# Split first input load, last residual add moved to VectorE, and finer-grained MLP waits and operation order

A Trainium2 kernel in raw Bass, reviewed for correctness before it was run.

## The reference

~~~python
import numpy as np
import jax
import jax.numpy as jnp
def _softmax(x, axis=-1):
    return jax.nn.softmax(x, axis=axis)
def _gelu(x):
    return jax.nn.gelu(x, approximate=True)
def _silu(x):
    return jax.nn.silu(x)
def _sigmoid(x):
    return jax.nn.sigmoid(x)
def _layernorm(x, axis=-1, eps=1e-05):
    m = jnp.mean(x, axis=axis, keepdims=True)
    v = jnp.var(x, axis=axis, keepdims=True)
    return (x - m) / jnp.sqrt(v + eps)
def _scatter_add(tgt, idx, src, axis=0):
    return tgt.at[idx].add(src)
def _segment_sum(src, seg, n):
    return jax.ops.segment_sum(src, seg, n)
kernel_name = 'mk_sandwich_d1_jaxref_r8_2f93e9'
def setup_inputs(seed: int=0):
    np.random.seed(seed)
    _w = jnp.asarray
    def _L0_attn_setup():
        import math
        import jax, jax.numpy as jnp
        import numpy as np
        N_HEAD = 16
        key = jax.random.key(seed)
        k1, k2, k3, k4 = jax.random.split(key, 4)
        B, T, C, R = (4, 256, 128, 64)
        std = 0.02
        return {'hidden_states': jax.random.normal(k1, (B, T, C), dtype=jnp.float32), 'W_basis': jax.random.normal(k2, (R, C), dtype=jnp.float32) * std, 'W_v': jax.random.normal(k3, (C, C), dtype=jnp.float32) * std, 'b_v': jnp.zeros((C,), dtype=jnp.float32), 'W_o': jax.random.normal(k4, (C, C), dtype=jnp.float32) * std, 'b_o': jnp.zeros((C,), dtype=jnp.float32)}
    _L0_attn_in = _L0_attn_setup()
    def _L0_ffn_setup():
        import jax, jax.numpy as jnp
        import numpy as np
        D_IN, D_HID = (128, 512)
        def _ternary(key, shape):
            return jax.random.randint(key, shape, -1, 2).astype(jnp.float32)
        def _tlin(x, w, s):
            return jnp.einsum('bsi,oi->bso', x, w) * s
        key = jax.random.key(seed)
        ks = jax.random.split(key, 12)
        inv = lambda fan: 1.0 / np.sqrt(fan).astype(np.float32)
        return {'x': jax.random.normal(ks[0], (4, 256, D_IN), dtype=jnp.float32), 'w1_w': _ternary(ks[1], (D_HID, D_IN)), 'w1_s': jax.random.uniform(ks[2], (D_HID,), dtype=jnp.float32) * inv(D_IN), 'w2_w': _ternary(ks[3], (D_HID, D_IN)), 'w2_s': jax.random.uniform(ks[4], (D_HID,), dtype=jnp.float32) * inv(D_IN), 'h1_w': _ternary(ks[5], (D_HID, D_HID)), 'h1_s': jax.random.uniform(ks[6], (D_HID,), dtype=jnp.float32) * inv(D_HID), 'h2_w': _ternary(ks[7], (D_HID, D_HID)), 'h2_s': jax.random.uniform(ks[8], (D_HID,), dtype=jnp.float32) * inv(D_HID), 'w3_w': _ternary(ks[9], (D_IN, D_HID)), 'w3_s': jax.random.uniform(ks[10], (D_IN,), dtype=jnp.float32) * inv(D_HID)}
    _L0_ffn_in = _L0_ffn_setup()
    _d = {'L0_attn_hidden_states': _L0_attn_in['hidden_states'], 'L0_attn_W_basis': _L0_attn_in['W_basis'], 'L0_attn_W_v': _L0_attn_in['W_v'], 'L0_attn_b_v': _L0_attn_in['b_v'], 'L0_attn_W_o': _L0_attn_in['W_o'], 'L0_attn_b_o': _L0_attn_in['b_o'], 'L0_ffn_w1_w': _L0_ffn_in['w1_w'], 'L0_ffn_w1_s': _L0_ffn_in['w1_s'], 'L0_ffn_w2_w': _L0_ffn_in['w2_w'], 'L0_ffn_w2_s': _L0_ffn_in['w2_s'], 'L0_ffn_h1_w': _L0_ffn_in['h1_w'], 'L0_ffn_h1_s': _L0_ffn_in['h1_s'], 'L0_ffn_h2_w': _L0_ffn_in['h2_w'], 'L0_ffn_h2_s': _L0_ffn_in['h2_s'], 'L0_ffn_w3_w': _L0_ffn_in['w3_w'], 'L0_ffn_w3_s': _L0_ffn_in['w3_s']}
    _x0 = _d['L0_attn_hidden_states']
    _d['L0_attn_hidden_states'] = jax.random.normal(jax.random.fold_in(jax.random.key(seed), 1), (8, 1024, 128), dtype=_x0.dtype)
    del _x0
    return _d
def reference(L0_attn_hidden_states, L0_attn_W_basis, L0_attn_W_v, L0_attn_b_v, L0_attn_W_o, L0_attn_b_o, L0_ffn_w1_w, L0_ffn_w1_s, L0_ffn_w2_w, L0_ffn_w2_s, L0_ffn_h1_w, L0_ffn_h1_s, L0_ffn_h2_w, L0_ffn_h2_s, L0_ffn_w3_w, L0_ffn_w3_s):
    def _L0_attn_ref(hidden_states, W_basis, W_v, b_v, W_o, b_o):
        import math
        import jax, jax.numpy as jnp
        import numpy as np
        N_HEAD = 16
        B, T, C = hidden_states.shape
        nh = N_HEAD
        hd = C // nh
        R = W_basis.shape[0]
        latent = hidden_states @ W_basis.T
        v = hidden_states @ W_v.T + b_v
        v = v.reshape(B, T, nh, hd).transpose(0, 2, 1, 3)
        scores = jnp.einsum('bqr,bkr->bqk', latent, latent) * (1.0 / math.sqrt(R))
        causal = jnp.tril(jnp.ones((T, T), dtype=bool))
        scores = jnp.where(causal[None, :, :], scores, -jnp.inf)
        att = jax.nn.softmax(scores, axis=-1)
        y = jnp.einsum('bqk,bhkd->bhqd', att, v)
        y = y.transpose(0, 2, 1, 3).reshape(B, T, C)
        out = y @ W_o.T + b_o
        return out
    def _L0_ffn_ref(x, w1_w, w1_s, w2_w, w2_s, h1_w, h1_s, h2_w, h2_s, w3_w, w3_s):
        import jax, jax.numpy as jnp
        import numpy as np
        D_IN, D_HID = (128, 512)
        def _ternary(key, shape):
            return jax.random.randint(key, shape, -1, 2).astype(jnp.float32)
        def _tlin(x, w, s):
            return jnp.einsum('bsi,oi->bso', x, w) * s
        h = jax.nn.silu(_tlin(x, w1_w, w1_s)) * _tlin(x, w2_w, w2_s)
        h = jax.nn.gelu(_tlin(h, h1_w, h1_s), approximate=False)
        h = jax.nn.gelu(_tlin(h, h2_w, h2_s), approximate=False)
        return _tlin(h, w3_w, w3_s)
    x = L0_attn_hidden_states
    x = x + _layernorm(_L0_attn_ref(_layernorm(x, axis=-1), L0_attn_W_basis, L0_attn_W_v, L0_attn_b_v, L0_attn_W_o, L0_attn_b_o), axis=-1)
    x = x + _layernorm(_L0_ffn_ref(_layernorm(x, axis=-1), L0_ffn_w1_w, L0_ffn_w1_s, L0_ffn_w2_w, L0_ffn_w2_s, L0_ffn_h1_w, L0_ffn_h1_s, L0_ffn_h2_w, L0_ffn_h2_s, L0_ffn_w3_w, L0_ffn_w3_s), axis=-1)
    return x
_drawn_inputs = setup_inputs
def setup_inputs(seed=0):
    import zlib
    import numpy as np
    out = dict(_drawn_inputs(seed))
    spreads = {'L0_attn_b_v': (0.0, 0.1), 'L0_attn_b_o': (0.0, 0.1)}
    factors = {}
    for name, (base, spread) in spreads.items():
        noise = np.random.default_rng([zlib.crc32(name.encode()), seed]).standard_normal(out[name].shape)
        drawn = base * np.exp(spread * noise) if base else spread * noise
        out[name] = jnp.asarray(drawn.astype(out[name].dtype))
    for name, factor in factors.items():
        out[name] = (out[name] * factor).astype(out[name].dtype)
    return out
~~~

## The kernel before

This version passed the check below.

Parts that the change does not touch are left out, as marked.

~~~python
from contextlib import ExitStack
import concourse.bass as bass
from concourse import mybir
F32 = mybir.dt.float32
F32R = mybir.dt.float32r
BF16 = mybir.dt.bfloat16
I32 = mybir.dt.int32
U32 = mybir.dt.uint32
ALU = mybir.AluOpType
ACT = mybir.ActivationFunctionType
AX_X = mybir.AxisListType.X
P = 128
BANK = 512
EPS = 1e-5
NEG = -3.0e38
def layer_kernel(nc, x, w_basis_dup_t, w_v, w_o_t, b_v, b_o, w_mlp_t, s_mlp, s_down, out):
    T = x.shape[1]
    B = x.shape[0]
    C = x.shape[2]
    R = w_basis_dup_t.shape[1] // 2
    HID = w_mlp_t.shape[1]
    KC = HID // P
    NT = T // P
    HALVES = T // BANK
    G = B * T // BANK
    GT = BANK // P
    SCALE = float(R) ** -0.5
# ... lines 28 to 30 left out
    NCH = len(chunks)
# ... lines 32 to 36 left out
    NMX = len(max_chunks)
    W1, W2, WH1, WH2, W3 = 0, 1, 2, 2 + KC, 2 + 2 * KC
    WK = W3 + 1
    W_STEP = 3
    w_late = range(W_STEP * (B // 2 - 1), WK)
    assert w_mlp_t.shape[0] == WK * P and KC * C == HID
    with ExitStack() as ctx:
        def sb(name, shape, dt=F32, scope=ctx):
            return scope.enter_context(nc.sbuf_tensor(name, shape, dt))
        def sem(name):
            return ctx.enter_context(nc.semaphore(name))
# ... lines 48 to 77 left out
        with ExitStack() as one:
# ... lines 79 to 95 left out
            row_max = sb("row_max", [P, 2, NT], F32, one)
        with ExitStack() as two:
            gate = sb("gate", [P, 2, BANK], F32, two)
            h1_full = sb("h1_full", [P, KC, BANK], F32, two)
# ... lines 100 to 107 left out
            yt = sb("yt", [P, BANK], F32, two)
            y_ln = sb("y_ln", [P, GT, C], F32, two)
        with ExitStack() as one:
            ps = lambda name, shape: one.enter_context(nc.psum_tensor(name, shape, F32))
            ps_prep = ps("ps_prep", [P, 2, BANK])
            ps_max = ps("ps_max", [P, 2, BANK])
            ps_s = ps("ps_s", [P, 2, BANK])
            ps_o = ps("ps_o", [P, 2, BANK])
        with ExitStack() as two:
            ps = lambda name, shape: two.enter_context(nc.psum_tensor(name, shape, F32))
            ps_t = ps("ps_t", [P, GT, P])
            ps_y = ps("ps_y", [P, GT, P])
            ps_g = ps("ps_g", [P, 2, BANK])
            ps_u = ps("ps_u", [P, 2, BANK])
            ps_h = ps("ps_h", [P, 2, BANK])
        consts_ready = sem("consts_ready")
        w_attn_loaded = sem("w_attn_loaded")
        w_mlp_loaded = sem("w_mlp_loaded")
        s_loaded = sem("s_loaded")
        x_loaded = sem("x_loaded")
        out_stored = sem("out_stored")
        setup_pe = sem("setup_pe")
        setup_dve = sem("setup_dve")
        pool_step = sem("pool_step")
        w_hi_ready = sem("w_hi_ready")
        w_lo_ready = sem("w_lo_ready")
        flag_step = sem("flag_step")
        ln1_step = sem("ln1_step")
        ln1_var = sem("ln1_var")
        ln1_rstd = sem("ln1_rstd")
        ln1_ready = sem("ln1_ready")
        xn_ready = sem("xn_ready")
        xn_dve_ready = sem("xn_dve_ready")
        t_done = sem("t_done")
        xt_ready = sem("xt_ready")
# ... lines 143 to 160 left out
        o_ln_ready = sem("o_ln_ready")
        x1_ready = sem("x1_ready")
        both_step = sem("both_step")
        both_var = sem("both_var")
# ... lines 165 to 173 left out
        h1_hi_ready = sem("h1_hi_ready")
        h1_ready = sem("h1_ready")
        h2_done = sem("h2_done")
        h2_act = sem("h2_act")
        h2_hi_ready = sem("h2_hi_ready")
        h2_ready = sem("h2_ready")
        h3_done = sem("h3_done")
        h3_act = sem("h3_act")
        h3_hi_ready = sem("h3_hi_ready")
        h3_ready = sem("h3_ready")
        y_done = sem("y_done")
        yt_ready = sem("yt_ready")
        y_back = sem("y_back")
        y_ln_ready = sem("y_ln_ready")
        out_ready = sem("out_ready")
        class Steps:
            def __init__(self, eng, semaphore, base):
                self.eng, self.sem, self.value = eng, semaphore, base
            def then(self, ins):
                ins.then_inc(self.sem, 1)
                self.value = self.value + 1
                self.eng.wait_ge(self.sem, self.value)
        def aggregate(v, steps, stats, mean, var, d, eps):
            n = C // 2
            v.tensor_tensor(mean, stats[:, :, 1], stats[:, :, 4], ALU.add)
            steps.then(v.tensor_tensor(d, stats[:, :, 1], stats[:, :, 4], ALU.subtract))
            v.tensor_scalar(mean, mean, 0.5, None, ALU.mult)
            v.scalar_tensor_tensor(out=var, in0=stats[:, :, 2], scalar=2 * n * eps,
                                   in1=stats[:, :, 5], op0=ALU.add, op1=ALU.add)
            steps.then(v.scalar_tensor_tensor(out=d, in0=d, scalar=0.25, in1=d, op0=ALU.mult, op1=ALU.mult))
            return v.scalar_tensor_tensor(out=var, in0=var, scalar=0.5 / n, in1=d,
                                          op0=ALU.mult, op1=ALU.add)
        AGGREGATE_STEPS = 2
        x_cols, y_cols = slice(0, GT), slice(GT, 2 * GT)
        LN1_STEPS = 2 + AGGREGATE_STEPS
        POST_STEPS = 1 + AGGREGATE_STEPS + 1
        BOTH_STEPS = 1 + AGGREGATE_STEPS
        block = ctx.enter_context(nc.Block())
        @block.sync
        def _(sp):
            xr = x.rearrange("b (t p) c -> b p t c", p=P)
            def load_x(b, b_dram):
                sp.dma_start(x_sb[:, bass.ts(b, NT), :], xr[b_dram]).then_inc(x_loaded, 16)
            load_x(0, 0)
            for dst, src in ((w_basis[:], w_basis_dup_t), (w_v_sb[:], w_v), (w_o_sb[:], w_o_t),
                             (b_v_col[:], b_v), (b_o_bc[:], b_o.to_broadcast([P, C]))):
                sp.dma_start(dst, src).then_inc(w_attn_loaded, 16)
            for b in range(1, B):
                sp.wait_ge(x_loaded, 16 * b)
                load_x(b, b)
                if b == 2:
                    sp.dma_start(w_raw[:], w_mlp_t.rearrange("(k p) n -> p k n", p=P)).then_inc(w_mlp_loaded, 16)
            sp.dma_start(scales[:], s_mlp).then_inc(s_loaded, 16)
            sp.dma_start(s_down_col[:], s_down).then_inc(s_loaded, 16)
            outr = out.rearrange("b (h t p) c -> (b h) p t c", p=P, t=GT)
            with sp.Fori(0, G) as g:
                sp.wait_ge(out_ready, g + 1)
                sp.dma_start(outr[bass.ds(g, 1)].rearrange("g p t c -> (g p) t c"),
                             x_sb[:, bass.ts(g, GT), :]).then_inc(out_stored, 16)
            sp.wait_ge(out_stored, 16 * G)
        @block.gpsimd
        def _(pool):
            st = Steps(pool, pool_step, 0)
            st.then(pool.memset(ident[:], 0.0))
            st.then(pool.affine_select(out=ident[:], in_=ident[:], compare_op=ALU.not_equal, fill=1.0,
                                       base=0, pattern=[[-1, P]], channel_multiplier=1))
            st.then(pool.tensor_copy(ident_bf[:], ident[:]))
            st.then(pool.memset(mask_q[:], 0.0))
            st.then(pool.affine_select(out=mask_q[:], in_=mask_q[:], compare_op=ALU.is_ge, fill=NEG,
                                       base=0, pattern=[[-1, P]], channel_multiplier=1))
            st.then(pool.memset(mask_k[:], 0.0))
            st.then(pool.affine_select(out=mask_k[:], in_=mask_k[:], compare_op=ALU.is_ge, fill=NEG,
                                       base=0, pattern=[[1, P]], channel_multiplier=-1))
            st.then(pool.memset(ones[:], 1.0))
            for p in range(2):
# ... lines 249 to 251 left out
            def copy_hm(b, p):
                for h in range(HALVES):
                    s = slice(h * BANK, (h + 1) * BANK)
                    pool.wait_ge(hi_ready, HALVES * b + h + 1)
                    pool.tensor_tensor(lat_hm[p][0:R, s], lat_hh[p][0:R, s].bitcast(F32),
                                       ones[0:R, 0:1].to_broadcast([R, BANK]),
# ... lines 258 to 264 left out
            def add_x1(b):
                pool.wait_ge(o_ln_ready, b + 1)
                xs = x_sb[:, bass.ts(b, NT), :]
                pool.tensor_tensor(xs, xs, o_ln[:], ALU.add).then_inc(x1_ready, 1)
            def rstd_both(n, cols=slice(None)):
                pool.wait_ge(both_var, n + 1)
                pool.tensor_tensor(ln_rstd[:, cols], ln_var[:, cols], minus_half[:, cols],
                                   ALU.pow).then_inc(both_ready, 1)
            def lo_weights(k):
                pool.wait_ge(w_hi_ready, k + 1)
                w = bass.ds(k, 1)
                pool.tensor_tensor(w_lo[:, w], w_raw[:, w], w_hi[:, w].bitcast(F32),
                                   ALU.subtract).then_inc(w_lo_ready, 1)
# ... lines 278 to 281 left out
            def step(b, p, weights=(), first=False, last=False):
                if not first:
                    rstd_post(b - 1)
                copy_hm(b + 1, 1 - p)
                for k in weights:
                    lo_weights(k)
                if last:
                    rstd_both(0)
                else:
                    rstd1(b + 2)
                if not first:
                    add_x1(b - 1)
            step(0, 0, [0, 1], first=True)
            step(1, 1, [2])
            with pool.Fori(1, B // 2 - 1) as i:
                step(2 * i, 0, [W_STEP * i, W_STEP * i + 1])
                step(2 * i + 1, 1, [W_STEP * i + 2])
            step(B - 2, 0, w_late, last=True)
            rstd_post(B - 2)
            add_x1(B - 2)
            def add_y(g):
                pool.wait_ge(y_ln_ready, g + 1)
                xs = x_sb[:, bass.ts(g, GT), :]
                pool.tensor_tensor(xs, xs, y_ln[:], ALU.add).then_inc(out_ready, 1)
            rstd_both(1, x_cols)
            rstd_post(B - 1)
            rstd_both(2, x_cols)
            add_x1(B - 1)
            with pool.Fori(2, G - 2) as g:
                rstd_both(g + 1)
                add_y(g - 2)
            for g in range(G - 2, G + 2):
                rstd_both(g + 1, y_cols)
                add_y(g - 2)
        @block.scalar
        def _(act):
            def normalise(b, h, halves=1):
                if h == 0:
                    act.wait_ge(ln1_ready, b + 1)
                for t in half_tiles[h]:
                    ins = act.activation(xn[:, t, :], x_sb[:, bass.ds(b * NT + t, 1), :],
                                         ACT.Identity, bias=ln_bias[:, t:t + 1], scale=ln_rstd[:, t:t + 1])
                ins.then_inc(xn_ready, halves)
            def copy_xt(b):
                for h in range(HALVES):
                    act.wait_ge(t_done, HALVES * b + h + 1)
                    act.copy(xt[:, h * BANK:(h + 1) * BANK], ps_prep[:, h, :]).then_inc(xt_ready, 1)
            def round_lat(b, p, h):
                act.wait_ge(lat_done, HALVES * b + h + 1)
                act.copy(lat_hh[p][:, h * BANK:(h + 1) * BANK], ps_prep[:, h, :]).then_inc(hi_ready, 1)
            def exp(b, j):
# ... lines 333 to 341 left out
            def copy_max_row(b, p, bank):
                for h in range(HALVES):
                    act.wait_ge(max_row_done, HALVES * b + h + 1)
                    act.mul(lat_hm[p][R:R + 1, h * BANK:(h + 1) * BANK], bank[R:R + 1, h, :],
                            -1.0).then_inc(max_row_ready, 1)
            def hi_weights(k):
                act.wait_ge(w_mlp_loaded, 16)
                w = bass.ds(k, 1)
                act.copy(w_hi[:, w], w_raw[:, w]).then_inc(w_hi_ready, 1)
            def round_xt(g):
                act.wait_ge(t2_done, g + 1)
                act.copy(xt_hi[:, 0, :], ps_t[:].rearrange("p t c -> p (t c)")).then_inc(xt2_hi_ready, 1)
            def step(b, p, first=False, reuse=True, prep=True, norm=True, weights=()):
                if prep and not first:
                    copy_xt(b + 1)
                exp(b, 0)
                if prep and not first:
                    round_lat(b + 1, 1 - p, 0)
                exp(b, 1)
# ... lines 361 to 413 left out
            def gelu2(g, c):
                act.wait_ge(h2_done, KC * g + c + 1)
                if c >= 2:
                    act.wait_ge(h2_ready, KC * g + c - 1)
                act.activation(h2_full[:, c % 2, :], ps_h[:, c % 2, :], ACT.Gelu,
                               scale=scales[:, 2, c:c + 1]).then_inc(h2_act, 1)
            def hi_h2(g, c):
                act.wait_ge(h2_act, KC * g + c + 1)
                act.copy(h2_hi[:, c, :], h2_full[:, c % 2, :]).then_inc(h2_hi_ready, 1)
            def gelu3(g, c):
                act.wait_ge(h3_done, KC * g + c + 1)
                if c >= 2:
                    act.wait_ge(h3_ready, KC * g + c - 1)
# ... lines 427 to 433 left out
                act.activation(yt[:], ps_y[:].rearrange("p t n -> p (t n)"), ACT.Copy,
                               scale=s_down_col[:, 0:1]).then_inc(yt_ready, 1)
            def mlp_step(g, has_t=True, has_3=True, has_y=True, last_o=False):
                silu(g, 0)
                silu(g, 1)
                if last_o:
                    copy_o(B - 1, 1, NT - 3)
                if has_3:
                    hi_h2(g - 1, KC - 1)
                if has_y:
                    scale_y(g - 2)
                hi_h1(g, 0)
                silu(g, 2)
                hi_h1(g, 1)
                silu(g, 3)
                hi_h1(g, 2)
                if last_o:
                    copy_o(B - 1, 1, NT - 2)
                if has_3:
                    gelu3(g - 1, 0)
                hi_h1(g, 3)
                if last_o:
                    copy_o(B - 1, 1, NT - 1)
                if has_3:
                    gelu3(g - 1, 1)
                    hi_h3(g - 1, 0)
                if has_t:
                    round_xt(g + 1)
                if has_3:
                    hi_h3(g - 1, 1)
                    for c in range(2, KC):
                        gelu3(g - 1, c)
                        hi_h3(g - 1, c)
                for c in range(KC):
                    gelu2(g, c)
                    if c < KC - 1:
                        hi_h2(g, c)
            act.wait_ge(s_loaded, 32)
            mlp_step(0, has_3=False, has_y=False, last_o=True)
            mlp_step(1, has_y=False)
            with act.Fori(2, G - 1) as g:
                mlp_step(g)
            mlp_step(G - 1, has_t=False)
            hi_h2(G - 1, KC - 1)
            scale_y(G - 2)
            for c in range(KC):
                gelu3(G - 1, c)
                hi_h3(G - 1, c)
            scale_y(G - 1)
        @block.vector
        def _(v):
            def setup():
                v.wait_ge(w_attn_loaded, 80)
                v.tensor_copy(b_v_bc[:], b_v_col[:].to_broadcast([P, P])).then_inc(setup_dve, 1)
                v.wait_ge(setup_pe, 1)
                v.tensor_copy(w_vo[:], ps_prep[:, 0, 0:P]).then_inc(setup_dve, 1)
                v.wait_ge(setup_pe, 2)
                v.tensor_tensor(b_vo_bc[:], ps_prep[:, 1, 0:P], b_o_bc[:], ALU.add).then_inc(setup_dve, 1)
            def ln1_stats(b, half):
                if half == 0:
                    v.wait_ge(x_loaded, 16 * (b + 1))
                for t in half_tiles[half]:
                    ins = v.bn_stats(bn[:, t, :], x_sb[:, bass.ds(b * NT + t, 1), :])
                ins.then_inc(ln1_step, 1)
            def ln1_variance(b):
                v.wait_ge(ln1_step, LN1_STEPS * b + 2)
                aggregate(v, Steps(v, ln1_step, LN1_STEPS * b + 2), bn[:], ln_mean[:], ln_var[:],
                          ln_t[:], EPS).then_inc(ln1_var, 1)
            def ln1_scale(b):
                v.wait_ge(ln1_rstd, b + 1)
                v.scalar_tensor_tensor(out=ln_bias[:], in0=ln_mean[:], scalar=-1.0, in1=ln_rstd[:],
                                       op0=ALU.mult, op1=ALU.mult).then_inc(ln1_ready, 1)
            def lo_lat(b, p):
                for h in range(HALVES):
                    s = slice(h * BANK, (h + 1) * BANK)
                    v.wait_ge(hi_ready, HALVES * b + h + 1)
                    v.tensor_copy(lat_hl[p][0:R, s], lat_hh[p][0:R, s])
                    v.tensor_tensor(lat_hl[p][R:P, s], ps_prep[R:P, h, :],
# ... lines 512 to 514 left out
            def bias_values(b, p, h):
                v.wait_ge(val_done, HALVES * b + h + 1)
                n = BANK // P
                v.tensor_tensor(values[p][:, h * n:(h + 1) * n, 0:C],
                                ps_prep[:, h, :].rearrange("p (t c) -> p t c", c=C),
                                b_vo_bc[:].unsqueeze(1).to_broadcast([P, n, C]),
                                ALU.add).then_inc(val_ready, 1)
            def take_max(b, n):
                t, k, width = max_chunks[n]
# ... lines 524 to 536 left out
            def post_variance(b, p, ins):
# ... lines 538 to 542 left out
                st.then(aggregate(v, st, post_bn[:], post_mean[:], post_v[:], post_t[:], 0.0))
                v.tensor_tensor(post_v[:], post_v[:], post_r2[:], ALU.add).then_inc(post_var, 1)
            def post_normalise(b, p, tiles):
                for t in tiles:
# ... lines 547 to 550 left out
            def prep_step(b, p, first=False, last=False):
# ... lines 552 to 584 left out
                post_stats(b, p, range(5, NT - 2))
            def x1_stats(g, first):
                for t in range(GT):
                    ins = v.bn_stats(bn[:, first + t, :], x_sb[:, bass.ds(g * GT + t, 1), :])
                return ins
            def both_variance(n, ins, cols=slice(None)):
                st = Steps(v, both_step, BOTH_STEPS * n)
                st.then(ins)
# ... lines 593 to 605 left out
            def gate_h1(g, c):
                v.wait_ge(gate_ready, KC * g + c + 1)
                v.wait_ge(u_done, KC * g + c + 1)
                v.scalar_tensor_tensor(out=h1_full[:, c, :], in0=ps_u[:, c % 2, :],
                                       scalar=scales[:, 1, c:c + 1], in1=gate[:, c % 2, :],
                                       op0=ALU.mult, op1=ALU.mult).then_inc(gated, 1)
            def lo_h1(g, c):
                v.wait_ge(h1_hi_ready, KC * g + c + 1)
                v.tensor_tensor(h1_lo[:, c, :], h1_full[:, c, :], h1_hi[:, c, :].bitcast(F32),
                                ALU.subtract).then_inc(h1_ready, 1)
            def lo_h2(g, c):
                v.wait_ge(h2_hi_ready, KC * g + c + 1)
                v.tensor_tensor(h2_lo[:, c, :], h2_full[:, c % 2, :], h2_hi[:, c, :].bitcast(F32),
                                ALU.subtract).then_inc(h2_ready, 1)
            def lo_h3(g, c):
                v.wait_ge(h3_hi_ready, KC * g + c + 1)
                v.tensor_tensor(h3_lo[:, c, :], h3_full[:, c % 2, :], h3_hi[:, c, :].bitcast(F32),
                                ALU.subtract).then_inc(h3_ready, 1)
            def y_stats(g):
                v.wait_ge(y_back, g + 1)
                for t in range(GT):
                    ins = v.bn_stats(bn[:, GT + t, :], ps_y[:, t, :])
                return ins
            def normalise_y(g, first=False):
                if not first:
                    v.wait_ge(out_ready, g)
                for t in range(GT):
                    a = GT + t
                    ins = v.tensor_scalar(y_ln[:, t, :], ps_y[:, t, :], ln_mean[:, a:a + 1],
                                          ln_rstd[:, a:a + 1], ALU.subtract, ALU.mult)
                ins.then_inc(y_ln_ready, 1)
            def mlp_step(g, has_x=True, has_t=True, has_3=True, has_y=True, first_y=False,
                         wait_x1=False, post=()):
                gate_h1(g, 0)
                gate_h1(g, 1)
                if has_3:
                    lo_h2(g - 1, KC - 1)
                lo_h1(g, 0)
                gate_h1(g, 2)
                lo_h1(g, 1)
                gate_h1(g, 3)
                if has_3 and has_x:
                    if wait_x1:
                        v.wait_ge(x1_ready, B)
                    ins = x1_stats(g + 2, 0)
                lo_h1(g, 2)
                if has_y:
                    ins = y_stats(g - 2)
                if not has_3:
                    lo_h1(g, 3)
                    ins = x1_stats(g + 2, 0)
                cols = slice(None) if has_x and has_y else x_cols if has_x else y_cols
                both_variance(g + 1, ins, cols)
                if has_3:
                    lo_h1(g, 3)
                    lo_h3(g - 1, 0)
                if has_t:
                    lo_xt(g + 1)
                if has_3:
                    lo_h3(g - 1, 1)
                v.wait_ge(both_ready, g + 2)
                if has_y:
                    normalise_y(g - 2, first_y)
                if has_3:
                    lo_h3(g - 1, 2)
                if has_x:
                    normalise_x1(g + 2)
                if has_3:
                    lo_h3(g - 1, 3)
                for c in range(KC - 1):
                    lo_h2(g, c)
                    if c < len(post):
                        post[c]()
            ln1_stats(0, 0)
            ln1_stats(0, 1)
            ln1_variance(0)
            setup()
            ln1_scale(0)
            for t in half_tiles[1]:
                ins = v.tensor_scalar(xn[:, t, :], x_sb[:, t, :], ln_mean[:, t:t + 1],
                                      ln_rstd[:, t:t + 1], ALU.subtract, ALU.mult)
            ins.then_inc(xn_dve_ready, 1)
            v.wait_ge(xn_ready, HALVES)
            ln1_stats(1, 0)
            ln1_stats(1, 1)
            ln1_variance(1)
            lo_lat(0, 0)
            for n in range(NMX):
                take_max(0, n)
                if n == 0:
# ... lines 696 to 700 left out
            join_max(0)
            prep_step(0, 0, first=True)
            prep_step(1, 1)
            with v.Fori(1, B // 2 - 1) as i:
                for p in range(2):
                    prep_step(2 * i + p, p)
            prep_step(B - 2, 0, last=True)
            post_variance(B - 2, 0, post_stats(B - 2, 0, range(NT - 2, NT)))
            v.wait_ge(both_ready, 1)
# ... lines 710 to 713 left out
            v.wait_ge(flag_step, 2)
            v.tensor_scalar(lo_flag[:], ps_prep[0:1, 1, 0:1], 0.0, None,
                            ALU.is_gt).then_inc(flag_step, 1)
            lo_xt(0)
            normalise_x1(1, GT)
            v.wait_ge(post_ready, B - 1)
            post_normalise(B - 2, 0, range(NT))
            v.wait_ge(s_loaded, 32)
            last = B - 1
            mlp_step(0, has_3=False, has_y=False,
                     post=[lambda: post_stats(last, 1, half_tiles[0]),
                           lambda: post_variance(last, 1, post_stats(last, 1, half_tiles[1]))])
            v.wait_ge(post_ready, B)
            mlp_step(1, has_y=False, post=[lambda: post_normalise(last, 1, half_tiles[0]),
                                           lambda: post_normalise(last, 1, half_tiles[1])])
            mlp_step(2, first_y=True, wait_x1=True)
            with v.Fori(3, G - 2) as g:
                mlp_step(g)
            mlp_step(G - 2, has_x=False)
            mlp_step(G - 1, has_x=False, has_t=False)
            lo_h2(G - 1, KC - 1)
            both_variance(G + 1, y_stats(G - 2), y_cols)
            lo_h3(G - 1, 0)
            lo_h3(G - 1, 1)
            v.wait_ge(both_ready, G + 2)
            normalise_y(G - 2)
            lo_h3(G - 1, 2)
            lo_h3(G - 1, 3)
            both_variance(G + 2, y_stats(G - 1), y_cols)
            v.wait_ge(both_ready, G + 3)
            normalise_y(G - 1)
        @block.tensor
        def _(pe):
            pe.wait_ge(consts_ready, 1)
            pe.wait_ge(w_attn_loaded, 80)
            pe.matmul(ps_prep[:, 0, 0:P], w_v_sb[:], w_o_sb[:], start=True, stop=True).then_inc(setup_pe, 1)
            pe.wait_ge(setup_dve, 1)
            pe.matmul(ps_prep[:, 1, 0:P], b_v_bc[:], w_o_sb[:], start=True, stop=True).then_inc(setup_pe, 1)
            pe.wait_ge(setup_dve, 3)
            def transpose_x(b, h):
                pe.wait_ge(xn_ready, HALVES * b + h + 1)
                for t in half_tiles[h]:
                    c = t * P - h * BANK
                    ins = pe.transpose(ps_prep[:, h, c:c + P], xn[:, t, :], ident[:])
                ins.then_inc(t_done, 1)
            def latents(b, h):
                pe.wait_ge(xt_ready, HALVES * b + h + 1)
                pe.matmul(ps_prep[:, h, :], w_basis[:], xt[:, h * BANK:(h + 1) * BANK],
                          start=True, stop=True).then_inc(lat_done, 1)
            def make_values(b, h):
                pe.wait_ge(lo_ready, HALVES * b + h + 1)
                for t in half_tiles[h]:
                    c = t * P - h * BANK
                    ins = pe.matmul(ps_prep[:, h, c:c + P], xt[:, t * P:(t + 1) * P], w_vo[:],
                                    start=True, stop=True)
                ins.then_inc(val_done, 1)
            def max_scores(b, p, n):
                t, k, width = max_chunks[n]
                if n == 0:
                    pe.wait_ge(hi_ready, HALVES * (b + 1))
                    pe.wait_ge(lo_ready, HALVES * b + 1)
                if n == 1:
                    pe.wait_ge(lo_ready, HALVES * (b + 1))
                if n >= 2:
                    pe.wait_ge(max_ready, NMX * b + n - 1)
                end = (t + 1) * P
                own = k + width == end
                ins = pe.matmul(ps_max[:, n % 2, 0:width], lat_hh[p][:, t * P:end],
                                lat_hl[p][:, k:k + width], start=True, stop=not own)
                if own:
                    ins = pe.matmul(ps_max[:, n % 2, width - P:width], ident_bf[:], mask_q[:],
                                    start=False, stop=True)
                ins.then_inc(max_scores_done, 1)
            def lay_max(b, bank):
                pe.wait_ge(max_joined, b + 1)
                pe.wait_ge(val_ready, HALVES * (b + 1))
                for t in range(NT):
                    h, c = divmod(t * P, BANK)
# ... lines 792 to 795 left out
            def scores(b, p, j):
                if j == 0:
                    pe.wait_ge(max_row_ready, HALVES * (b + 1))
                    pe.wait_ge(hm_ready, HALVES * (b + 1))
                for n, (jj, q, width) in enumerate(chunks):
                    if jj != j:
# ... lines 802 to 822 left out
            def prep_step(b, p, first=False):
# ... lines 824 to 826 left out
                if not first:
                    pe.wait_ge(max_row_ready, HALVES * (b + 1))
                    transpose_x(b + 1, 0)
                    transpose_x(b + 1, 1)
# ... lines 831 to 884 left out
            def transpose_x1(g):
                pe.wait_ge(xn2_ready, g + 1)
                for t in range(GT):
                    ins = pe.transpose(ps_t[:, t, :], xn2[:, t, :], ident[:])
                ins.then_inc(t2_done, 1)
# ... lines 890 to 892 left out
            for t in range(NT - 3):
# ... lines 894 to 897 left out
                if t == NT - 4:
                    pe.wait_ge(flag_step, 1)
                    pe.matmul(ps_prep[0:1, 1, 0:1], lo_max[:], ones[:, 0:1], start=True,
                              stop=True).then_inc(flag_step, 1)
            scores(last, 1, NT - 1)
            pe.wait_ge(flag_step, 3)
            any_lo = pe.value_load(lo_flag[0:1, 0:1], min_val=0, max_val=1)
            def product(bank, weights, hi, lo, general, ready=None, before=0):
                for k, (chunk, cols) in enumerate(weights):
                    if ready is not None:
                        pe.wait_ge(ready, before + k + 1)
                    passes = [(w_hi, hi), (w_hi, lo)] + ([(w_lo, hi)] if general else [])
                    for n, (w, h) in enumerate(passes):
                        ins = pe.matmul(bank, w[:, chunk, cols], h[:, k, :], start=(k == 0 and n == 0),
                                        stop=(k == len(weights) - 1 and n == len(passes) - 1))
                return ins
            def columns(c):
                return slice(c * P, (c + 1) * P)
            def up(g, c, general):
                if c == 0:
                    pe.wait_ge(xt2_ready, g + 1)
                if c >= 2:
                    pe.wait_ge(gated, KC * g + c - 1)
                product(ps_g[:, c % 2, :], [(W1, columns(c))], xt_hi, xt_lo, general).then_inc(g_done, 1)
                product(ps_u[:, c % 2, :], [(W2, columns(c))], xt_hi, xt_lo, general).then_inc(u_done, 1)
            def hidden2(g, general, first=False):
                pe.wait_ge(h1_ready, KC * (g + 1))
                for c in range(KC):
                    if first and c < 2:
                        pe.wait_ge(o_ready, NT * B - 1 + c)
                    if c >= 2:
                        pe.wait_ge(h2_act, KC * g + c - 1)
                    elif not first:
                        pe.wait_ge(h3_act, KC * g + c - 1)
                    product(ps_h[:, c % 2, :], [(WH1 + k, columns(c)) for k in range(KC)], h1_hi, h1_lo,
                            general).then_inc(h2_done, 1)
            def hidden3(g, c, general):
                if c == 0:
                    pe.wait_ge(h2_ready, KC * (g + 1))
                if c >= 2:
                    pe.wait_ge(h3_act, KC * g + c - 1)
                product(ps_h[:, c % 2, :], [(WH2 + k, columns(c)) for k in range(KC)], h2_hi, h2_lo,
                        general).then_inc(h3_done, 1)
            def down(g, general, first=False):
                if not first:
                    pe.wait_ge(y_ln_ready, g)
                product(ps_y[:].rearrange("p t n -> p (t n)"), [(W3, columns(k)) for k in range(KC)],
                        h3_hi, h3_lo, general, h3_ready, KC * g).then_inc(y_done, 1)
            def transpose_y(g):
                pe.wait_ge(yt_ready, g + 1)
                for t in range(GT):
                    ins = pe.transpose(ps_y[:, t, :], yt[:, t * P:(t + 1) * P], ident[:])
                ins.then_inc(y_back, 1)
            def mlp_step(g, general, has_t=True, has_3=True, has_y=True, first=False):
                if first:
                    pe.wait_ge(probs_ready, NCH * B)
                up(g, 0, general)
                up(g, 1, general)
                if first:
                    attend(last, 1, NT - 3)
                if has_t:
                    transpose_x1(g + 1)
                up(g, 2, general)
                up(g, 3, general)
                if first:
                    attend(last, 1, NT - 2)
                    attend(last, 1, NT - 1)
                if has_y:
                    transpose_y(g - 2)
                if has_3:
                    for c in range(KC):
                        hidden3(g - 1, c, general)
                hidden2(g, general, first)
                if has_3:
                    down(g - 1, general, not has_y)
            def mlp(general):
                mlp_step(0, general, has_3=False, has_y=False, first=True)
                mlp_step(1, general, has_y=False)
                with pe.Fori(2, G - 1) as g:
                    mlp_step(g, general)
                mlp_step(G - 1, general, has_t=False)
                for c in range(KC):
                    hidden3(G - 1, c, general)
                    if c == 0:
                        transpose_y(G - 2)
# ... lines 983 to 988 left out
def kernel(**inputs):
# ... lines 990 to 1011 left out
    for name, value in in_map.items():
        value = np.ascontiguousarray(value)
        arrays[name + "_dram"] = value
        args.append(nc.dram_tensor(name + "_dram", value.shape, mb.dt.from_np(value.dtype),
                                   kind="ExternalInput").ap())
    x = in_map["x"]
    args.append(nc.dram_tensor("out_dram", x.shape, mb.dt.from_np(x.dtype), kind="ExternalOutput").ap())
# ... lines 1019 to 1022 left out
~~~

## The change

The change shortens the kernel's start, its steady MLP loop and its tail. The first batch of x arrives as two DMAs with a semaphore each, so statistics can begin on the first half. In the MLP, `hidden2` and `hidden3` wait chunk by chunk for their inputs instead of for all four, and the ScalarE and VectorE work is reordered so that the third layer advances earlier. VectorE performs the last residual add itself and signals SP through `last_out_ready`, which saves a hop through GpSimd.

~~~diff
--- before.py
+++ after.py
@@ -123,8 +123,9 @@
         consts_ready = sem("consts_ready")
         w_attn_loaded = sem("w_attn_loaded")
         w_mlp_loaded = sem("w_mlp_loaded")
         s_loaded = sem("s_loaded")
+        x0_loaded = [sem(f"x0_loaded{h}") for h in range(HALVES)]
         x_loaded = sem("x_loaded")
         out_stored = sem("out_stored")
         setup_pe = sem("setup_pe")
         setup_dve = sem("setup_dve")
@@ -185,8 +186,9 @@
         yt_ready = sem("yt_ready")
         y_back = sem("y_back")
         y_ln_ready = sem("y_ln_ready")
         out_ready = sem("out_ready")
+        last_out_ready = sem("last_out_ready")
         class Steps:
             def __init__(self, eng, semaphore, base):
                 self.eng, self.sem, self.value = eng, semaphore, base
             def then(self, ins):
@@ -211,26 +213,31 @@
         block = ctx.enter_context(nc.Block())
         @block.sync
         def _(sp):
             xr = x.rearrange("b (t p) c -> b p t c", p=P)
-            def load_x(b, b_dram):
-                sp.dma_start(x_sb[:, bass.ts(b, NT), :], xr[b_dram]).then_inc(x_loaded, 16)
-            load_x(0, 0)
+            for h in range(HALVES):
+                s = half_tiles[h]
+                sp.dma_start(x_sb[:, s.start:s.stop, :], xr[0, :, s.start:s.stop]).then_inc(x0_loaded[h], 16)
             for dst, src in ((w_basis[:], w_basis_dup_t), (w_v_sb[:], w_v), (w_o_sb[:], w_o_t),
                              (b_v_col[:], b_v), (b_o_bc[:], b_o.to_broadcast([P, C]))):
                 sp.dma_start(dst, src).then_inc(w_attn_loaded, 16)
             for b in range(1, B):
-                sp.wait_ge(x_loaded, 16 * b)
-                load_x(b, b)
+                if b > 1:
+                    sp.wait_ge(x_loaded, 16 * (b - 1))
+                sp.dma_start(x_sb[:, bass.ts(b, NT), :], xr[b]).then_inc(x_loaded, 16)
                 if b == 2:
                     sp.dma_start(w_raw[:], w_mlp_t.rearrange("(k p) n -> p k n", p=P)).then_inc(w_mlp_loaded, 16)
             sp.dma_start(scales[:], s_mlp).then_inc(s_loaded, 16)
             sp.dma_start(s_down_col[:], s_down).then_inc(s_loaded, 16)
             outr = out.rearrange("b (h t p) c -> (b h) p t c", p=P, t=GT)
-            with sp.Fori(0, G) as g:
-                sp.wait_ge(out_ready, g + 1)
+            def store(g):
                 sp.dma_start(outr[bass.ds(g, 1)].rearrange("g p t c -> (g p) t c"),
                              x_sb[:, bass.ts(g, GT), :]).then_inc(out_stored, 16)
+            with sp.Fori(0, G - 1) as g:
+                sp.wait_ge(out_ready, g + 1)
+                store(g)
+            sp.wait_ge(last_out_ready, 1)
+            store(G - 1)
             sp.wait_ge(out_stored, 16 * G)
         @block.gpsimd
         def _(pool):
             st = Steps(pool, pool_step, 0)
@@ -309,11 +316,12 @@
             add_x1(B - 1)
             with pool.Fori(2, G - 2) as g:
                 rstd_both(g + 1)
                 add_y(g - 2)
-            for g in range(G - 2, G + 2):
+            for g in range(G - 2, G + 1):
                 rstd_both(g + 1, y_cols)
                 add_y(g - 2)
+            rstd_both(G + 2, y_cols)
         @block.scalar
         def _(act):
             def normalise(b, h, halves=1):
                 if h == 0:
@@ -445,13 +453,13 @@
                 hi_h1(g, 0)
                 silu(g, 2)
                 hi_h1(g, 1)
                 silu(g, 3)
+                if has_3:
+                    gelu3(g - 1, 0)
                 hi_h1(g, 2)
                 if last_o:
                     copy_o(B - 1, 1, NT - 2)
-                if has_3:
-                    gelu3(g - 1, 0)
                 hi_h1(g, 3)
                 if last_o:
                     copy_o(B - 1, 1, NT - 1)
                 if has_3:
@@ -488,11 +496,13 @@
                 v.wait_ge(setup_pe, 1)
                 v.tensor_copy(w_vo[:], ps_prep[:, 0, 0:P]).then_inc(setup_dve, 1)
                 v.wait_ge(setup_pe, 2)
                 v.tensor_tensor(b_vo_bc[:], ps_prep[:, 1, 0:P], b_o_bc[:], ALU.add).then_inc(setup_dve, 1)
-            def ln1_stats(b, half):
-                if half == 0:
-                    v.wait_ge(x_loaded, 16 * (b + 1))
+            def ln1_stats(b, half, first=False):
+                if first:
+                    v.wait_ge(x0_loaded[half], 16)
+                elif half == 0:
+                    v.wait_ge(x_loaded, 16 * b)
                 for t in half_tiles[half]:
                     ins = v.bn_stats(bn[:, t, :], x_sb[:, bass.ds(b * NT + t, 1), :])
                 ins.then_inc(ln1_step, 1)
             def ln1_variance(b):
@@ -643,27 +653,26 @@
                 lo_h1(g, 0)
                 gate_h1(g, 2)
                 lo_h1(g, 1)
                 gate_h1(g, 3)
-                if has_3 and has_x:
-                    if wait_x1:
-                        v.wait_ge(x1_ready, B)
+                if not has_3:
+                    lo_h1(g, 2)
+                    lo_h1(g, 3)
+                if wait_x1:
+                    v.wait_ge(x1_ready, B)
+                if has_x:
                     ins = x1_stats(g + 2, 0)
-                lo_h1(g, 2)
                 if has_y:
                     ins = y_stats(g - 2)
-                if not has_3:
-                    lo_h1(g, 3)
-                    ins = x1_stats(g + 2, 0)
                 cols = slice(None) if has_x and has_y else x_cols if has_x else y_cols
                 both_variance(g + 1, ins, cols)
                 if has_3:
+                    lo_h3(g - 1, 0)
+                    lo_h1(g, 2)
                     lo_h1(g, 3)
-                    lo_h3(g - 1, 0)
+                    lo_h3(g - 1, 1)
                 if has_t:
                     lo_xt(g + 1)
-                if has_3:
-                    lo_h3(g - 1, 1)
                 v.wait_ge(both_ready, g + 2)
                 if has_y:
                     normalise_y(g - 2, first_y)
                 if has_3:
@@ -675,10 +684,10 @@
                 for c in range(KC - 1):
                     lo_h2(g, c)
                     if c < len(post):
                         post[c]()
-            ln1_stats(0, 0)
-            ln1_stats(0, 1)
+            ln1_stats(0, 0, first=True)
+            ln1_stats(0, 1, first=True)
             ln1_variance(0)
             setup()
             ln1_scale(0)
             for t in half_tiles[1]:
@@ -741,8 +750,11 @@
             lo_h3(G - 1, 3)
             both_variance(G + 2, y_stats(G - 1), y_cols)
             v.wait_ge(both_ready, G + 3)
             normalise_y(G - 1)
+            v.wait_ge(y_ln_ready, G)
+            xs = x_sb[:, (G - 1) * GT:G * GT, :]
+            v.tensor_tensor(xs, xs, y_ln[:], ALU.add).then_inc(last_out_ready, 1)
         @block.tensor
         def _(pe):
             pe.wait_ge(consts_ready, 1)
             pe.wait_ge(w_attn_loaded, 80)
@@ -920,25 +932,22 @@
                     pe.wait_ge(gated, KC * g + c - 1)
                 product(ps_g[:, c % 2, :], [(W1, columns(c))], xt_hi, xt_lo, general).then_inc(g_done, 1)
                 product(ps_u[:, c % 2, :], [(W2, columns(c))], xt_hi, xt_lo, general).then_inc(u_done, 1)
             def hidden2(g, general, first=False):
-                pe.wait_ge(h1_ready, KC * (g + 1))
                 for c in range(KC):
                     if first and c < 2:
                         pe.wait_ge(o_ready, NT * B - 1 + c)
                     if c >= 2:
                         pe.wait_ge(h2_act, KC * g + c - 1)
                     elif not first:
                         pe.wait_ge(h3_act, KC * g + c - 1)
                     product(ps_h[:, c % 2, :], [(WH1 + k, columns(c)) for k in range(KC)], h1_hi, h1_lo,
-                            general).then_inc(h2_done, 1)
+                            general, h1_ready if c == 0 else None, KC * g).then_inc(h2_done, 1)
             def hidden3(g, c, general):
-                if c == 0:
-                    pe.wait_ge(h2_ready, KC * (g + 1))
                 if c >= 2:
                     pe.wait_ge(h3_act, KC * g + c - 1)
                 product(ps_h[:, c % 2, :], [(WH2 + k, columns(c)) for k in range(KC)], h2_hi, h2_lo,
-                        general).then_inc(h3_done, 1)
+                        general, h2_ready if c == 0 else None, KC * g).then_inc(h3_done, 1)
             def down(g, general, first=False):
                 if not first:
                     pe.wait_ge(y_ln_ready, g)
                 product(ps_y[:].rearrange("p t n -> p (t n)"), [(W3, columns(k)) for k in range(KC)],
~~~

## The check

The check is the build for the chip, then a run in the instruction-level simulator with its race detector on. The run must end, and the outputs must be finite and agree with the reference within bounds. The ways it can end:

A. it passes
B. a data race: two accesses to the same memory (SBUF, PSUM or DRAM) that nothing orders, a PSUM bank conflict among them
C. a semaphore race: a wait that different increments can meet, or an increment or clear that is not ordered with a wait and can change what the wait sees
D. deadlock or hang: instructions wait on each other for ever, whether the build finds the cycle, the simulator stops, or the run times out
E. NaN or inf turns up in an output or on the way
F. wrong values: finite, but they differ from the reference by more than the check allows
G. a read of memory that was never written or still holds another tile's data, or an access out of bounds
H. the build refuses the kernel: no space, an operand or instruction that the hardware rules do not allow, or a check of the builder such as low-precision accumulation
I. the chip stops the program with an error

## The review, before the run

Sizes: B=8, NT=8, HALVES=2, KC=4, G=16, GT=4.

**Input load.** Each half of batch 0 has its own semaphore, and `ln1_stats(0, half, first=True)` waits 16 on it. Batches 1 to 7 bring `x_loaded` to 16·b. They are serialised by `sp.wait_ge(x_loaded, 16 * (b - 1))`, and the reader waits `16 * b`. Safe. `s.start`/`s.stop` need `half_tiles` to hold ranges; its definition is not shown, but its uses fit.

**Output.** Pool now runs `add_y(0..14)`, so `out_ready` ends at 15. SP's loop waits 1 to 15, and `normalise_y(15)` waits 15. `rstd_both(G + 2, y_cols)` keeps `both_ready` at 19 for the `G + 3` wait. The last add waits `y_ln_ready` ≥ 16. Its x rows were ordered by `v.wait_ge(x1_ready, B)`. Sixteen stores give 256 on `out_stored`. Safe.

**VectorE and ScalarE order, deadlock.** `lo_h3(g-1, 0)` now precedes `lo_h1(g, 2)`. It needs `hi_h3(g-1, 0)`, hence `gelu3(g-1, 1)` and `hidden3(g-1, 1)`. Those need `lo_h2(g-1, 3)` and gates 0 to 3, all earlier on VectorE. `gelu3(g-1, 0)` before `hi_h1(g, 2)` needs only PE work that does not wait on chunk 2 of h1. No cycle. `h1_ready`, `h2_ready` and `h3_ready` still count in chunk order. `lo_xt` still precedes `normalise_x1`, so `xn2` and `ps_t` stay ordered.

**`hidden2`.** With `c == 0`, `product` waits for each h1 chunk before reading it. Bank reuse keeps its explicit waits: `h3_act` ≥ 4g−1 covers `gelu3(g-1, 2)`, and the first step uses `o_ready`. Safe.

**`hidden3`, bank 0 of `ps_h`.** The removed `pe.wait_ge(h2_ready, KC * (g + 1))` did two jobs. It covered the operands, and it proved that `gelu2(g, 2)` and `gelu2(g, 3)` had finished reading `ps_h`. Now the first `start=True` matmul into `ps_h[:, 0, :]` waits only for `h2_ready` ≥ 4g+1, which is `lo_h2(g, 0)`.

Inside the loop another path restores the order. `hidden3(g)` runs in step g+1 after `up(g+1, 2)`, which waits `gated` ≥ 4(g+1)+1. That gate needs `silu(g+1, 0)`, and ScalarE runs it after every `gelu2(g, c)`. Steps 1 to 15 are covered.

The tail has no `up`. After `mlp_step(G - 1, general, has_t=False)`, PE goes straight to `hidden3(G - 1, 0, general)`, so g=15:
- `hidden2(15, 2)` fills `ps_h[:, 0, :]`, and `gelu2(15, 2)` reads it on ScalarE after `h2_done` ≥ 63 and `h2_ready` ≥ 61.
- `hidden3(15, 0)` at k=0 writes the same bank after `h2_ready` ≥ 61.
- PE's last `h2_act` wait, in `hidden2(15, 3)`, is 62, which proves only `gelu2(15, 1)`.
- `down(14)` waits `y_ln_ready` and `h3_ready` up to 60. The latter comes from `hi_h3(14, 3)`, which ScalarE runs before `gelu2(15, 0)`.
- `h2_ready` ≥ 61 proves `hi_h2(15, 0)`, also before `gelu2(15, 2)`.

Both accesses hang on the same increment and no edge joins them. A wait for `h2_act` ≥ 63 is missing. The k=2 wait (`h2_ready` ≥ 63) would imply it, but the bank has already been written at k=0 and k=1. The Trainium skill's PSUM page makes such a pair the programmer's to order: TensorE writing and ScalarE reading one bank and quadrant is a collision.

In time, the fourth `hidden2` product and `down(14)` lie between, so the values probably come out right. A detector that works from ordering should still report it. Bank 1 is safe: `hidden3(15, 1)` follows the k=3 wait, 64.

**Other reuse.** `h2_full` and `h3_full` still rely on `h2_done`/`h3_done`, whose increments come after all four chunk waits. Numerics and layouts are unchanged.

Least trust: `hidden3(G - 1, 0)` in the PE tail, against `gelu2(G - 1, 2)`.

A 15%, B 76%, C 2%, D 2%, E 0.5%, F 1.5%, G 0.5%, H 2%, I 0.5%

Forecast: B

## The result

The version failed with a data race.

~~~text
PsumBankConflict: PSUM bank conflict (core 0): Activation READ(ps_h) and the earlier PE WRITE(ps_h) both use PSUM bank 6, partitions 0-31, and nothing orders them: the earlier instruction is PE instruction #2405 and engine Activation is only synchronized with PE instructions through #2387. Two engines may not access one 2048-byte PSUM bank within the same 32-partition quadrant at the same time, reads included and whether or not their bytes overlap (here partitions 0-127 on PE and 0-127 on Activation): the bank is one single-ported RAM per partition and the hardware does not arbitrate. On trn2 the NEFF runs to completion and NRT reports TRAINIUM_NC_ERROR_TYPE_PSUM_COLLISION (NRT_EXEC_COMPLETED_WITH_ERR, code 1004), a colliding read can return corrupted data and a colliding Activation or DVE write is mostly dropped; measured for every pairing of a PE write, an Activation read or write and a DVE read or write in one block, clean across quadrants and across banks. Order the two with a semaphore wait, or put them on different banks. (neuron-cc's scheduler fences such pairs, in a pass concourse does not run; Tile serializes the accesses to each PSUM bank.)
Prior Instruction I-4937 :  PE Matmult out=[dt.float32@ps_h_set:[[1024, 128], [1, 512]]] in=[dt.float32r@h2_lo_set:[[2048, 128], [1, 512]], dt.float32r@w_hi_set+3072:[[5632, 128], [1, 128]]] start_tensor_calc=False stop_tensor_calc=False tile_size=(128, 128) tile_position=(0, 0) 
Current Instruction I-1228 : ACT Activation wait:S[h2_ready]>=61 out=[dt.float32@h2_full_set:[[1024, 128], [1, 512]]] in=[dt.float32@ps_h_set:[[1024, 128], [1, 512]], 0, dt.float32@scales_set+10:[[16, 128], [1, 1]], 0] func=ActivationFunctionType.Gelu  update:S[h2_act]++1
~~~

## The repair

A later version passed the same check. Against the failing version:

~~~diff
--- before.py
+++ after.py
@@ -937,19 +937,21 @@
                     if first and c < 2:
                         pe.wait_ge(o_ready, NT * B - 1 + c)
                     if c >= 2:
                         pe.wait_ge(h2_act, KC * g + c - 1)
                     elif not first:
                         pe.wait_ge(h3_act, KC * g + c - 1)
                     product(ps_h[:, c % 2, :], [(WH1 + k, columns(c)) for k in range(KC)], h1_hi, h1_lo,
                             general, h1_ready if c == 0 else None, KC * g).then_inc(h2_done, 1)
             def hidden3(g, c, general):
-                if c >= 2:
+                if c < 2:
+                    pe.wait_ge(h2_act, KC * g + c + 3)
+                else:
                     pe.wait_ge(h3_act, KC * g + c - 1)
                 product(ps_h[:, c % 2, :], [(WH2 + k, columns(c)) for k in range(KC)], h2_hi, h2_lo,
                         general, h2_ready if c == 0 else None, KC * g).then_inc(h3_done, 1)
             def down(g, general, first=False):
                 if not first:
                     pe.wait_ge(y_ln_ready, g)
                 product(ps_y[:].rearrange("p t n -> p (t n)"), [(W3, columns(k)) for k in range(KC)],
                         h3_hi, h3_lo, general, h3_ready, KC * g).then_inc(y_done, 1)
             def transpose_y(g):
~~~

## Why

**What the message names.** `WK` is `W3 + 1` = 11, so one partition of `w_hi` holds 11·512 = 5632 elements, the row step in the PE operand. Offset 3072 is 6·512, which is chunk 6 = `WH2`, columns 0. The moving operand is `h2_lo` with no offset. The write is therefore `hidden3(g, 0)` at k=0, second pass, into `ps_h[:, 0, :]`.

The read waits `S[h2_ready]>=61` and takes `scales_set+10`. In `gelu2(g, c)` the wait is `KC * g + c - 1`, and `scales[:, 2, c:c + 1]` is offset 8 + c. So c=2 and g=15, and the read is `gelu2(15, 2)`, also of `ps_h[:, 0, :]`. `ps_t` and `ps_y` take one bank each, `ps_g` and `ps_u` two each, so this is bank 6, as reported.

**The fault.** The change removed this wait from `hidden3`:

`pe.wait_ge(h2_ready, KC * (g + 1))`

In its place came `h2_ready if c == 0 else None, KC * g`, which waits chunk by chunk. The old wait of 64 covered the operands. It also implied that every `gelu2(15, c)` had finished, because `lo_h2` follows `hi_h2`, which follows `h2_act`. The new first wait is 61, which proves `lo_h2(15, 0)` and what it depends on, and so no `gelu2` of step 15 beyond `gelu2(15, 0)`. PE's last `h2_act` wait, in `hidden2(15, 3)`, is 62, which is `gelu2(15, 1)`. Nothing makes PE wait for `gelu2(15, 2)` before that write, and `gelu2(15, 2)` is itself released by the same 61.

**The instruction numbers fit.** `gelu2(15, 2)` waits `h2_done` ≥ 63, the last matmul of `hidden2(15, 2)`. If that is #2387, waits are not numbered and `general` is false, then `hidden2(15, 3)` adds 8 matmuls and `down(14)` adds 8. The first two of `hidden3(15, 0)` are then #2404 and #2405. The message says `through #2387` and `#2405`.

**Why only the tail.** For g ≤ 14, `hidden3(g)` runs in step g+1, after `up(g+1, 2)`. That call waits `gated` ≥ 4(g+1)+1, which needs `silu(g+1, 0)`, behind every `gelu2(g, c)` on ScalarE. After `mlp_step(G - 1, general, has_t=False)` there is no `up`.

**The repair.** The new branch adds

`pe.wait_ge(h2_act, KC * g + c + 3)`

for c < 2. At g=15, c=0 it waits 63, the completion of `gelu2(15, 2)`, before any matmul of `hidden3(15, 0)` touches bank 6. This is a cure: the reader's own increment now orders the write after the read. It cannot close a cycle, because `gelu2(15, 2)` needs `h2_done` 63 and `h2_ready` 61, neither of which comes from `hidden3(15)`.

At c=1 the wait is 64. PE already had that from the k=3 `h2_ready` wait in `hidden3(15, 0)`, so there it is redundant, as it is in the loop trips. The `else` branch keeps the old `h3_act` wait. The waits for k=1, k=2 and k=3 remain staged, so part of the finer waiting survives.

The split load, `last_out_ready`, the moved `gelu3`, the VectorE reorder and the chunked wait in `hidden2` supply no part of the missing edge, and the repair leaves them alone.

**Not settled.** No run isolates the `hidden3` edit. Whether the VectorE and ScalarE reordering changed how close the two accesses come in time is not shown.

## On a chip

Yes, it can do harm: the Trainium skill's PSUM page reports that a TensorE write and a ScalarE read of one bank and quadrant at the same time raise `PSUM_COLLISION` (status 1004) and that the read mostly returns wrong data. Even without a collision, by the code, a `start=True` matmul landing first would replace the values that `gelu2(15, 2)` still has to read. How often either happens on hardware is not run.

## The review in hindsight

The review named the right letter, the right pair and the right trip. The deciding step was to ask what else the removed wait had proved: "It covered the operands, and it proved that `gelu2(g, 2)` and `gelu2(g, 3)` had finished reading `ps_h`." It then looked for another path to that fact, found one through `gated` for the loop, and saw that the tail has no `up`. Its `h2_ready` count of 61 is the one in the message; 62 and 63 follow from the code.

One remark was weak: "In time, the fourth `hidden2` product and `down(14)` lie between, so the values probably come out right." That takes ScalarE to be free to read as soon as `h2_done` reaches 63. But `gelu2(15, 2)` also waits for `h2_ready` ≥ 61, as the review itself had noted. On VectorE, `lo_h2(15, 0)` comes straight after `lo_h3(14, 3)`, which also releases the last chunk of `down(14)`. If VectorE is the late engine, PE and ScalarE can stand waiting for the same increment. The message calls the PE write the earlier of the two, so in that run the simulator took the write first.

## What to carry to other kernels

When a wait for all chunks is loosened to a wait per chunk, list everything the old value implied, including that earlier readers of the destination bank had finished. An operand-ready semaphore does not by itself free the output bank; check for a wait that implies the increment of the last instruction that reads that bank. Recheck the drained tail separately, since a loop trip may be protected by work of the next step that the tail lacks. For PSUM, order every pair of engines by bank and quadrant.
